# Two-layer transformer: linear and causal attention with two expert-routing stages

A Trainium2 kernel in raw Bass, and a series of changes to it. Each change is traced through the code, then its result is given.

The kernel software-pipelines 16 batches of 512 tokens through `x_phase` and `y_phase`, which each compute engine runs on its own queue; semaphores alone order the engines. Layer 0 uses linear attention scaled by `kv_scale`, with gated experts on PSUM banks `fa` and `facc`. Layer 1 computes causal softmax attention: `scores` by query fills `ba` so that `maxima` can put negated row maxima in `nm`, then `scores` by key adds `mask_k` and the maxima, and the scalar engine takes `Exp` into `probs`. `vp` carries the values with a column of ones for the denominators, and `KT` carries rows of ones that bring in the maxima. A last stage normalises the rows, picks tokens for 16 experts, and gathers and scatters them by indirect DMA.

## The inputs

The reference program's inputs, by name, type and shape:

~~~text
L0_attn_x: float32 [16, 512, 128]
L0_attn_Wq: float32 [128, 128]
L0_attn_bq: float32 [128]
L0_attn_Wk: float32 [128, 128]
L0_attn_bk: float32 [128]
L0_attn_Wv: float32 [128, 128]
L0_attn_bv: float32 [128]
L0_attn_Wo: float32 [128, 128]
L0_attn_bo: float32 [128]
L0_attn_m: float32 [16]
L0_ffn_gate_w: float32 [8, 128]
L0_ffn_gate_bias: float32 [8]
L0_ffn_w1: float32 [8, 128, 128]
L0_ffn_w3: float32 [8, 128, 128]
L0_ffn_w2: float32 [8, 128, 128]
L0_ffn_sw1: float32 [256, 128]
L0_ffn_sw3: float32 [256, 128]
L0_ffn_sw2: float32 [128, 256]
L1_attn_Wq: float32 [128, 128]
L1_attn_Wk: float32 [128, 128]
L1_attn_Wv: float32 [128, 128]
L1_attn_Wo: float32 [128, 128]
L1_ffn_norm_weight: float32 [128]
L1_ffn_router_weight: float32 [16, 128]
L1_ffn_router_bias: float32 [16]
L1_ffn_fc1_weight: float32 [16, 512, 128]
L1_ffn_fc1_bias: float32 [16, 512]
L1_ffn_fc2_weight: float32 [16, 128, 512]
L1_ffn_fc2_bias: float32 [16, 128]
~~~

## The kernel

This version passes the check below. Parts that the changes do not touch are left out, as marked.

~~~python
import numpy as np
import concourse.bass as bass
import concourse.mybir as mybir
from contextlib import ExitStack
F32, BF16, F16, I32, I16, U16 = (mybir.dt.float32, mybir.dt.bfloat16, mybir.dt.float16, mybir.dt.int32, mybir.dt.int16,
                                 mybir.dt.uint16)
ALU = mybir.AluOpType
ACT = mybir.ActivationFunctionType
X = mybir.AxisListType.X
P = 128
BATCH, SEQ, D = 16, 512, 128
Q = SEQ // P
TOK = BATCH * SEQ
TILES = TOK // P
HEADS, HD = 16, 8
E0, TOPK, SHARED = 8, 2, 2
U0 = E0 + SHARED
E1, FF = 16, 512
CAP = TOK // E1
FC = FF // P
CC = CAP // P
EPS = 1e-5
L2_EPS_SQ = 1e-24
SCALE = float(1.0 / np.sqrt(HD))
MASKED = -1.0e38
PARTS = 3
QK_ROWS = PARTS * PARTS * HD
MX_ROW = QK_ROWS
K_ROWS = QK_ROWS + PARTS
FILLS = HEADS // 2 * 5
ADDED = U0 - 1
ROW = D + E1
GJ = TILES // 8
def build_kernel(nc, a, out):
    ctx = ExitStack()
    with ctx:
        def sb(name, shape, dt=F32):
            return ctx.enter_context(nc.sbuf_tensor(name, shape, dt))
        early = ExitStack()
        def sb1(name, shape, dt=F32):
            return early.enter_context(nc.sbuf_tensor(name, shape, dt))
        def sem(name):
            return ctx.enter_context(nc.semaphore(name))
        qk_parts = nc.dram_tensor("qk_parts", (BATCH, 2, 2 * PARTS - 1, P, SEQ), BF16, kind="Internal").ap()
        xn_rows = nc.dram_tensor("xn_rows", (TOK, ROW), F32, kind="Internal").ap()
        out_rows = out.rearrange("b s d -> (b s) d")
        fa = [ctx.enter_context(nc.psum_tensor(f"fa{i}", [P, 512], F32)) for i in range(3)]
        facc = ctx.enter_context(nc.psum_tensor("facc", [P, 512], F32))
        ba = [ctx.enter_context(nc.psum_tensor(f"ba{i}", [P, 512], F32)) for i in range(3)]
        bo = ctx.enter_context(nc.psum_tensor("bo", [P, 512], F32))
# ... lines 51 to 130 left out
        QT = sb1("QT", [P, HEADS, SEQ], BF16)
        KT = sb1("KT", [P, HEADS, SEQ], BF16)
# ... lines 133 to 150 left out
        W = TOK // 8
# ... lines 152 to 160 left out
        def sb2(name, shape, dt=F32):
            return choice.enter_context(nc.sbuf_tensor(name, shape, dt))
        keys = sb2("keys", [P, W], I32)
        search = ExitStack()
        def sb3(name, shape, dt=F32):
            return search.enter_context(nc.sbuf_tensor(name, shape, dt))
# ... lines 167 to 181 left out
        LT = sb3("LT", [P, W])
# ... lines 183 to 218 left out
        S = {n: sem(n) for n in names}
        block = ctx.enter_context(nc.Block())
        FW, EW, BW = 16 * 11, 16 * 3, 16 * 7
        def apart(eng):
            eng.nop(nofuse=True)
        def bcast_rows(v, n):
            return v.rearrange("(o n) -> o n", o=1)[0].partition_broadcast(P)
# ... lines 226 to 246 left out
        def _(sp):
# ... lines 248 to 254 left out
            ):
                sp.dma_start(dst, src).then_inc(S["s_wfront"], 16)
            for dst, src in ((w1, "w1"), (w3, "w3"), (w2, "w2")):
                sp.dma_start(dst[:], a["L0_" + src]).then_inc(S["s_wexperts"], 16)
# ... lines 259 to 271 left out
            def back_dmas(b, half):
                if isinstance(b, int) and b == 0:
                    sp.wait_ge(S["s_pad"], 3)
                else:
                    sp.wait_ge(S["s_st"], FILLS * b - (1 - half) * FILLS // 2)
# ... lines 277 to 290 left out
            def row_dmas(b):
                sp.wait_ge(S["s_row"], b + 1)
                apart(sp)
                sp.dma_start(xn_rows[bass.ts(b, SEQ)].rearrange("(q p) c -> p q c", p=P)[:, :, 0:D], row[:]).then_inc(S["s_rowd"], 16)
            def residual_dmas(b):
                sp.wait_ge(S["s_x3"], b + 1)
                apart(sp)
                x3b = x3[:, b * Q:(b + 1) * Q] if isinstance(b, int) else x3[:, bass.ts(b, Q)]
                sp.dma_start(out_rows[bass.ts(b, SEQ)].rearrange("(q p) c -> p q c", p=P), x3b).then_inc(S["s_x3d"], 16)
            def load_x(b):
                sp.wait_ge(S["s_lnf"], b)
# ... lines 302 to 304 left out
            def both(step, b):
                step(b, 0)
                step(b, 1)
# ... lines 308 to 345 left out
            with sp.Fori(1, E1 // 2) as i:
                for k in range(2):
                    sp.wait_ge(S["s_ys"], 2 * i + k - 1)
                    apart(sp)
                    weights(2 * i + k, k)
            sp.wait_ge(S["s_sc"], 16 * CC * E1)
            sp.wait_ge(S["s_x3d"], 16 * BATCH)
        @block.gpsimd
        def _(pool):
            c = [0]
            def const(ins):
                c[0] += 1
                ins.then_inc(S["s_cst"], 1)
                pool.wait_ge(S["s_cst"], c[0])
            for t in (ident, identb):
                const(pool.memset(t[:], 0.0))
                const(pool.affine_select(t[:], t[:], [[-1, P]], ALU.not_equal, 1.0, base=0, channel_multiplier=1))
            const(pool.memset(mask_q[:], 0.0))
            last_ = mask_q[:, SEQ - P:]
            const(pool.affine_select(last_, last_, [[-1, P]], ALU.is_ge, MASKED, base=0, channel_multiplier=1))
            const(pool.memset(mask_k[:], 0.0))
            const(pool.affine_select(mask_k[:], mask_k[:], [[1, P]], ALU.is_ge, MASKED, base=0, channel_multiplier=-1))
            const(pool.memset(blockdiag[:], 1.0))
            const(pool.affine_select(blockdiag[:], blockdiag[:], [[-HD, HEADS], [0, HD]], ALU.is_ge, 0.0, base=0, channel_multiplier=1))
            const(pool.affine_select(blockdiag[:], blockdiag[:], [[HD, HEADS], [0, HD]], ALU.is_ge, 0.0, base=HD - 1, channel_multiplier=-1))
            const(pool.memset(below[:], 1.0))
            const(pool.affine_select(below[:], below[:], [[1, E0], [-1, E0]], ALU.is_ge, 0.0, base=-1, channel_multiplier=0))
            const(pool.iota(pcol[:], [[1, 1]], base=0, channel_multiplier=1, allow_small_or_imprecise_dtypes=True))
            const(pool.iota(tcol[:], [[1, 8], [8, GJ]], base=0, channel_multiplier=0, allow_small_or_imprecise_dtypes=True))
            pool.memset(mhalf[:], -0.5).then_inc(S["s_one"], 1)
            def power(dst, src, ready, done, count):
                pool.wait_ge(S[ready], count)
                pool.tensor_tensor(dst, src, mhalf[:, 0:src.shape[-1]], ALU.pow).then_inc(S[done], 1)
            def add_gated(f, e):
                pool.wait_ge(S["s_gd"], ADDED * f + e + 1)
                pool.wait_ge(S["s_x1g"], ADDED * f + e)
                pool.tensor_tensor(x1[:], x1[:], gd[:, e % 2], ALU.add).then_inc(S["s_x1g"], 1)
            def max_parts(b, half):
                heads = slice(half * HEADS // 2, (half + 1) * HEADS // 2)
                done = 6 * b + 3 * half
                pool.wait_ge(S["s_red"], FILLS * b + (half + 1) * FILLS // 2)
                apart(pool)
                pool.tensor_copy(nmp[:, half, :, 0], nm[:, :, heads]).then_inc(S["s_mstep"], 1)
                pool.wait_ge(S["s_mstep"], done + 1)
                apart(pool)
                pool.tensor_tensor(nmr[:, :, heads], nm[:, :, heads], nmp[:, half, :, 0], ALU.subtract).then_inc(S["s_mstep"], 1)
                pool.wait_ge(S["s_mstep"], done + 2)
                apart(pool)
                pool.tensor_copy(nmp[:, half, :, 1], nmr[:, :, heads]).then_inc(S["s_mstep"], 1)
                pool.wait_ge(S["s_mstep"], done + 3)
                apart(pool)
                pool.tensor_tensor(nmp[:, half, :, 2], nmr[:, :, heads], nmp[:, half, :, 1], ALU.subtract).then_inc(S["s_nmp"], 1)
            def choice_constants():
# ... lines 399 to 415 left out
                pool.wait_ge(S["s_ec"], 13)
                pool.tensor_tensor(digit_by[:], weight[:, :, None].to_broadcast([P, 8, 3]), sides[:, None, :].to_broadcast([P, 8, 3]), ALU.mult)\
                    .then_inc(S["s_ec"], 1)
                pool.wait_ge(S["s_ec"], 14)
# ... lines 420 to 426 left out
            def x_phase(f, b, t, g):
                for e in range(U0):
                    if b is not None and e == 6:
                        max_parts(b, 0)
                    if g is not None and e == 3:
                        power(f_rs[:, 0:Q], f_ve[:, 0:Q], "s_varf", "s_rsf", 2 * g + 1)
                    if g is not None and e == 5:
                        pool.wait_ge(S["s_x"], 16 * g + 16)
                        pool.wait_ge(S["s_wfront"], FW)
                        pool.wait_ge(S["s_x1"], g)
                        pool.tensor_tensor(xres[:], xin[:], b_o0[:, None, :].to_broadcast([P, Q, D]), ALU.add).then_inc(S["s_xres"], 1)
                    if f is not None and e >= 2:
                        add_gated(f, e - 2)
                if f is not None:
                    add_gated(f, E0)
                if b is not None:
                    max_parts(b, 1)
            def y_phase(b, f, r, t):
                if r is not None:
                    power(b_rs[:], b_ve[:], "s_varb", "s_rsb", r + 1)
                if r is not None:
                    for w in range(2):
                        pool.wait_ge(S["s_r1"], 2 * r + w + 1)
                        apart(pool)
                        pool.tensor_copy(qkp[:, w, 1], qkr[:, w]).then_inc(S["s_p2"], 1)
                        pool.wait_ge(S["s_p2"], 2 * r + w + 1)
                        pool.tensor_tensor(qkp[:, w, 2], qkr[:, w], qkp[:, w, 1], ALU.subtract).then_inc(S["s_p3"], 1)
                if t is not None:
                    power(t_rs[:], t_ve[:], "s_vart", "s_rst", 2 * t + 1)
                    power(t_rs2[:], t_ve[:], "s_vart", "s_rst", 2 * t + 2)
                if f is not None:
                    power(f_rs[:, 0:Q], f_ve[:, 0:Q], "s_varf", "s_rsf", 2 * f + 2)
                if isinstance(f, int) and f == 0:
                    choice_constants()
            looped(pool, x_phase, y_phase)
            pool.wait_ge(S["s_l1c"], BATCH)
            pool.wait_ge(S["s_rowd"], 16 * BATCH)
            pool.memset(ones[:], 1.0).then_inc(S["s_ec"], 1)
            pool.tensor_copy(tile_of[:], tcol[:, :, :, None].to_broadcast([P, 8, GJ, E1])).then_inc(S["s_ec"], 1)
            def gather(k, c):
                pool.indirect_dma_start(got[k % 2][:, c], None, xn_rows, bass.IndirectOffsetOnAxis(cur[k][:, c:c + 1], 0)).then_inc(S[f"s_got{k % 2}"], 16)
# ... lines 468 to 476 left out
            def pool_expert(e, k, more_rows=True):
# ... lines 478 to 485 left out
                pool.wait_ge(S["s_sc"], 16 * CC * e)
                apart(pool)
                for c in range(CC):
                    pool.indirect_dma_start(out_rows, bass.IndirectOffsetOnAxis(cur[k][:, c:c + 1], 0), contrib[k % 2][:, c], None,
# ... lines 490 to 495 left out
        def scores(pe, b, n, by_key):
            pair, f = divmod(n, 5)
            h = 2 * pair + (f // 2 if f < 4 else 0)
            bank = ba[n % 3]
            if f in (0, 2):
                groups = [(h, 3 if not by_key else 0, 0)]
            elif f in (1, 3):
                groups = [(h, 2, 0), (h, 0, 384)] if not by_key else [(h, 1, 0), (h, 3, 384)]
            else:
                groups = [(h, 1, 0), (h + 1, 1, 256)] if not by_key else [(h, 2, 0), (h + 1, 2, 256)]
            diagonal = []
            for head, blk, col in groups:
                first_ = not diagonal
                if by_key:
                    w = SEQ - blk * P
                    pe.matmul(bank[:, col:col + w], lhsT=KT[0:K_ROWS, head, blk * P:(blk + 1) * P],
                              rhs=QT[0:K_ROWS, head, blk * P:], start=first_, stop=False)
                    diagonal.append(col // P)
                else:
                    w = (blk + 1) * P
                    last = pe.matmul(bank[:, col:col + w], lhsT=QT[0:QK_ROWS, head, blk * P:(blk + 1) * P],
                                     rhs=KT[0:QK_ROWS, head, 0:w], start=first_, stop=len(groups) == 1)
                    diagonal.append((col + w) // P - 1)
            n_, step_ = len(diagonal), max(diagonal[-1] - diagonal[0], 1)
            blocks = bank[:].rearrange("p (n k) -> p n k", k=P)[:, diagonal[0]:diagonal[-1] + 1:step_]
            mask = mask_k if by_key else mask_q[:, SEQ - P:]
            if by_key or n_ > 1:
                last = pe.matmul(blocks, lhsT=identb[:], rhs=mask[:, None, :].to_broadcast([P, n_, P]), start=False, stop=True)
            last.then_inc(S["s_st" if by_key else "s_S"], 1)
        def down_bank(e):
            return facc if e % 2 else fa[2]
        def prob_block(h, blk):
            slot, k = (h // 2) % 3, h % 2
            if blk == 0:
                return probs[:, slot, 2 * k, :]
            if blk == 1:
                return probs[:, slot, 2 * k + 1, 0:384]
            if blk == 3:
                return probs[:, slot, 2 * k + 1, 384:512]
            return probs[:, slot, 4, 256 * k:256 * k + 256]
        @block.tensor
        def _(pe):
            def transposes(bank, src, done):
                for q in range(Q):
                    last = pe.transpose(bank[:, q * P:(q + 1) * P], src[:, q], ident[:])
                last.then_inc(S[done], 1)
            def f_turn_x(f):
                pe.wait_ge(S["s_lnf"], f + 1)
                pe.wait_ge(S["s_sil"], U0 * f)
                transposes(fa[0], f_n, "s_T1")
# ... lines 546 to 565 left out
            def f_kvo(f):
                pe.wait_ge(S["s_kvm"], f + 1)
                pe.matmul(fa[1][:, 0:D], lhsT=kvm[:], rhs=w_o0[:], start=True, stop=True).then_inc(S["s_kvo"], 1)
# ... lines 569 to 574 left out
            def f_turn_x1(f):
                pe.wait_ge(S["s_x1n"], f + 1)
                transposes(fa[0], f_n, "s_T2")
# ... lines 578 to 611 left out
            def r_q(r):
                pe.wait_ge(S["s_nT3"], r + 1)
                pe.matmul(facc[:], lhsT=w_qk[:, 0].rearrange("p d h -> p (d h)"), rhs=b_nT[:], start=True, stop=True).then_inc(S["s_q"], 1)
            def r_k(r):
                pe.wait_ge(S["s_r1"], 2 * r + 1)
                pe.matmul(facc[:], lhsT=w_qk[:, 1].rearrange("p d h -> p (d h)"), rhs=b_nT[:], start=True, stop=True).then_inc(S["s_k"], 1)
# ... lines 618 to 622 left out
            def t_turn(t):
                pe.wait_ge(S["s_norm"], 4 * t + 4)
                transposes(bo, ao, "s_aTt")
# ... lines 626 to 644 left out
            T_STEPS = {1: t_turn, 2: t_out}
# ... lines 646 to 661 left out
            def x_phase(f, b, t, g):
                def fill(n):
                    if b is None:
                        return
                    if n == 0:
                        pe.wait_ge(S["s_qk0"], 16 * 2 * PARTS * (b + 1))
                        pe.wait_ge(S["s_exp"], FILLS * b)
                    if n == FILLS // 2:
                        pe.wait_ge(S["s_qk1"], 16 * 2 * PARTS * (b + 1))
                    if n >= 3:
                        pe.wait_ge(S["s_red"], FILLS * b + n - 2)
                    scores(pe, b, n, False)
                if isinstance(f, int) and f == 0:
                    pe.wait_ge(S["s_wexperts"], EW)
                fill(0)
                if f is not None:
                    up(f, 0)
                fill(1)
                if f is not None:
                    up3(f, 0)
                if t is not None:
                    turn_outputs(t, 3)
                fill(2)
                for e in range(U0):
                    fills = iter(fills_of[e])
                    def next_fill():
                        n = next(fills, None)
                        if n is not None:
                            fill(n)
                    next_fill()
                    if f is not None and e + 1 < U0:
                        up(f, e + 1)
                    next_fill()
                    next_fill()
                    if f is not None and e + 1 < U0:
                        up3(f, e + 1)
                    if t is not None and e in T_STEPS:
                        T_STEPS[e](t)
                    if f is not None and e > 0:
                        down(f, e - 1)
                    next_fill()
                    if b is not None and e == 7:
                        turn_maxima(b, 0)
                if g is not None:
                    f_turn_x(g)
                if f is not None:
                    down(f, U0 - 1)
            def y_phase(b, f, r, t):
# ... lines 710 to 736 left out
                def if_b(step, *args):
                    if b is not None:
                        step(b, *args)
                def if_f(step, *args):
                    if f is not None:
                        step(f, *args)
                def if_r(step):
                    if r is not None:
                        step(r)
                def if_t(step, *args):
                    if t is not None:
                        step(t, *args)
# ... lines 749 to 786 left out
                outputs(3)
            pe.wait_ge(S["s_wfront"], FW)
            pe.wait_ge(S["s_one"], 1)
            looped(pe, x_phase, y_phase)
            pe.wait_ge(S["s_gj"], 1)
# ... lines 792 to 794 left out
            def across(col, pattern, src, ready, n, done):
                pe.wait_ge(S[ready], n)
                pe.matmul(fa[2][:, col:col + src.shape[-1]], lhsT=pattern[:], rhs=src[:], start=True, stop=True).then_inc(S[done], 1)
# ... lines 798 to 852 left out
        def _(act):
            def copy(dst, src, ready, n, done):
                act.wait_ge(S[ready], n)
                act.activation(dst, src, ACT.Copy).then_inc(S[done], 1)
            act.wait_ge(S["s_wfront"], FW)
            act.activation(inv_scaling[:], m_b[:], ACT.Exp, scale=-1.0).then_inc(S["s_scal"], 1)
            act.wait_ge(S["s_scal"], 3)
            act.activation(inv_scaling[:], inv_scaling[:], ACT.Exp, scale=-float(np.log(SEQ))).then_inc(S["s_scal"], 1)
            def x_phase(f, b, t, g):
                if f is not None:
                    act.activation(warm[:], m_b[:, 0:1], ACT.Silu)
                for e in range(U0):
                    if f is not None:
                        act.wait_ge(S["s_h1"], U0 * f + e + 1)
                        act.wait_ge(S["s_hh"], U0 * f + max(e - 1, 0))
                        act.activation(sil[:, e % 2], fa[0][:], ACT.Silu).then_inc(S["s_sil"], 1)
                    if f is not None and e >= 2:
                        if e == 2:
                            act.wait_ge(S["s_gates"], f + 1)
                        act.wait_ge(S["s_ym"], U0 * f + e - 1)
                        act.wait_ge(S["s_x1g"], ADDED * f + max(e - 3, 0))
                        for q in range(Q):
                            last = act.activation(gd[:, e % 2, q], down_bank(e - 2)[:, q * D:(q + 1) * D], ACT.Copy, scale=gates[:, q, e - 2:e - 1])
                        last.then_inc(S["s_gd"], 1)
                    if t is not None:
                        if e == 1:
                            copy(b_nT[:], bo[:], "s_aTt", t + 1, "s_aT")
                    if b is not None and e == 8:
                        copy(nmT[:, 0], bo[:].bitcast(BF16)[0:PARTS * HEADS // 2, 0:SEQ], "s_nmt", 2 * b + 1, "s_nmT")
                if f is not None:
                    act.wait_ge(S["s_x1g"], ADDED * f + ADDED - 2)
                    copy(gd[:, E0 % 2], down_bank(E0)[:].rearrange("p (q d) -> p q d", q=Q), "s_ym", U0 * f + E0 + 1, "s_gd")
                if g is not None:
                    copy(f_nT[:], fa[0][:], "s_T1", g + 1, "s_nT1")
            def y_phase(b, f, r, t):
                def exps(first, last):
                    if b is None:
                        return
                    for n in range(first, last + 1):
                        pair, f_ = divmod(n, 5)
                        act.wait_ge(S["s_st"], FILLS * b + n + 1)
                        if f_ == 0:
                            act.wait_ge(S["s_pv"], 4 * b + max(pair - 1, 0) // 2)
                        act.activation(probs[:, pair % 3, f_], ba[n % 3][:], ACT.Exp, scale=SCALE).then_inc(S["s_exp"], 1)
                if b is not None:
                    act.activation(warm[:], m_b[:, 0:1], ACT.Exp, scale=0.0)
                exps(0, 4)
                if b is not None:
                    copy(nmT[:, 1], bo[:].bitcast(BF16)[0:PARTS * HEADS // 2, 0:SEQ], "s_nmt", 2 * b + 2, "s_nmT")
                if r is not None:
                    copy(b_nT[:], facc[:], "s_T3", r + 1, "s_nT3")
                exps(5, 5)
                if f is not None:
                    act.wait_ge(S["s_kvqe"], Q * f + Q)
                    act.activation(sq[:].rearrange("p q (w d) -> p q w d", w=2), kvq[:].rearrange("p q (w d) -> p q w d", w=3)[:, :, 0:3:2],
                                   ACT.Square).then_inc(S["s_sq"], 1)
                exps(6, 7)
                if r is not None:
                    act.wait_ge(S["s_qkw"], 48 * r)
                    copy(qkp[:, 0, 0], facc[:], "s_q", r + 1, "s_p1")
                exps(8, 14)
                if r is not None:
                    copy(qkp[:, 1, 0], facc[:], "s_k", r + 1, "s_p1")
                exps(15, 19)
                if f is not None:
                    copy(qnT[:], fa[0][:], "s_qT", f + 1, "s_qnT")
                exps(20, 24)
                if f is not None:
                    copy(kvo[:], fa[1][:, 0:D], "s_kvo", f + 1, "s_kvoc")
                exps(25, 29)
                if t is not None:
                    act.wait_ge(S["s_T4"], t + 1)
                    act.activation(rowT[:], facc[:], ACT.Copy, scale=norm_col[:]).then_inc(S["s_nT4"], 1)
                exps(30, 36)
                if f is not None:
                    copy(f_nT[:], fa[0][:], "s_T2", f + 1, "s_nT2")
                exps(37, 39)
                if f is not None:
                    act.wait_ge(S["s_lgx"], f + 1)
                    act.activation(sc[:], lg[:], ACT.Exp).then_inc(S["s_exf"], 1)
                if r is not None:
                    act.wait_ge(S["s_pv"], 4 * r)
                    copy(vp[:, :, :, 0:HD], facc[:].rearrange("p (q h d) -> p q h d", q=Q, h=HEADS), "s_v", r + 1, "s_vp")
# ... lines 936 to 971 left out
        def _(dve):
            class Steps:
                def __init__(self, name, per_batch):
                    self.sem, self.per, self.n, self.b, self.paired = S[name], per_batch, 0, 0, False
                def start(self, b):
                    assert self.n in (0, self.per), self.n
                    self.b, self.n = b, 0
                def __call__(self, ins, wait=True):
                    self.n += 1
                    ins.then_inc(self.sem, 1)
                    if wait:
                        dve.wait_ge(self.sem, self.b * self.per + self.n)
                        apart(dve)
                def last(self):
                    dve.wait_ge(self.sem, self.b * self.per + self.n)
                    apart(dve)
                def halves(self, op):
                    for half in range(2):
                        if self.paired or half:
                            dve.wait_ge(self.sem, self.b * self.per + self.n - 1)
                            apart(dve)
                        self.n += 1
                        op(slice(half * Q // 2, (half + 1) * Q // 2)).then_inc(self.sem, 1)
                    self.paired = True
                def join(self):
                    self.paired = False
                    dve.wait_ge(self.sem, self.b * self.per + self.n)
                    apart(dve)
            fc, rc, tc = Steps("s_fc", 59), Steps("s_rstep", 8), Steps("s_tc", 11)
            def stats(step, x, st, mv):
                for q in range(Q):
                    step(dve.bn_stats(st[:, q], x[:, q]), q == Q - 1)
                for q in range(Q):
                    step(dve.bn_aggr(mv[:, q], st[:, q]), q == Q - 1)
            def center(dst, x, mv, rs, done):
                for q in range(Q):
                    last = dve.tensor_scalar(dst(q), x[:, q], mv[:, q, 0:1], rs[:, q:q + 1], ALU.subtract, ALU.mult)
                last.then_inc(S[done], 1)
            dve.memset(vp[:], 0.0).then_inc(S["s_pad"], 1)
            dve.memset(KT[64:96], 1.0).then_inc(S["s_pad"], 1)
            dve.wait_ge(S["s_pad"], 2)
            dve.memset(vp[:, :, :, HD:HD + 1], 1.0).then_inc(S["s_pad"], 1)
            dve.wait_ge(S["s_wfront"], FW)
            dve.wait_ge(S["s_scal"], 1)
            dve.tensor_scalar(inv_scaling[:], inv_scaling[:], 1.0, None, ALU.add).then_inc(S["s_scal"], 1)
            dve.wait_ge(S["s_scal"], 2)
            dve.reciprocal(inv_scaling[:], inv_scaling[:]).then_inc(S["s_scal"], 1)
            dve.wait_ge(S["s_scal"], 4)
            dve.wait_ge(S["s_one"], 1)
            dve.tensor_tensor(kv_scale[:], blockdiag[:], inv_scaling[:, :, None].to_broadcast([P, HEADS, HD]), ALU.mult).then_inc(S["s_scal"], 1)
            dve.wait_ge(S["s_scal"], 5)
            def f_norm(f):
                fc.start(f)
                dve.wait_ge(S["s_x"], 16 * f + 16)
                stats(fc, xin, f_st, f_mv)
                dve.tensor_scalar(f_ve[:, 0:Q], f_mv[:, :, 1], EPS, None, ALU.add).then_inc(S["s_varf"], 1)
            def f_center(f):
                dve.wait_ge(S["s_rsf"], 2 * f + 1)
                center(lambda q: f_n[:, q], xin, f_mv, f_rs, "s_lnf")
            def f_bias(f, half):
                for q in range(2 * half, 2 * half + 2):
                    dve.wait_ge(S["s_kvq"], Q * f + q + 1)
                    dve.tensor_tensor(kvq[:, q], fa[(q + 1) % 3][:, 0:3 * D], b_kvq[:], ALU.add).then_inc(S["s_kvqe"], 1)
            def f_l2(f):
                dve.wait_ge(S["s_sq"], f + 1)
                fc.halves(lambda q: dve.tensor_reduce(n2[:, q], sq[:, q].rearrange("p q (g d) -> p (q g) d", d=HD), X, ALU.add))
                fc.halves(lambda q: dve.tensor_scalar(n2[:, q], n2[:, q], L2_EPS_SQ, None, ALU.max))
                fc.halves(lambda q: dve.tensor_scalar(rn[:, q].bitcast(I32), n2[:, q].bitcast(I32), -0.5, float(0x5F3759DF), ALU.mult, ALU.add))
                f_newton(1)
# ... lines 1041 to 1045 left out
            def f_scale(f):
                f_newton(2)
                fc.join()
                for w in range(2):
                    heads = kvq[:, :, 2 * w * D:(2 * w + 1) * D].rearrange("p q (h d) -> p q h d", d=HD)
                    last = dve.tensor_tensor(heads, heads, rn[:, :, w * HEADS:(w + 1) * HEADS, None].to_broadcast([P, Q, HEADS, HD]), ALU.mult)
                last.then_inc(S["s_kqn"], 1)
            def f_kvm(f):
                dve.wait_ge(S["s_kvt"], f + 1)
                dve.tensor_tensor(kvm[:], fa[2][:, 0:P], kv_scale[:].rearrange("p h d -> p (h d)"), ALU.mult).then_inc(S["s_kvm"], 1)
            def f_x1(f):
                dve.wait_ge(S["s_at0"], f + 1)
# ... lines 1058 to 1065 left out
            def f_logits(f):
                dve.wait_ge(S["s_lgm"], f + 1)
                dve.tensor_copy(lg[:], fa[1][:, 0:Q * E0].rearrange("p (q e) -> p q e", q=Q)).then_inc(S["s_lge"], 1)
                dve.wait_ge(S["s_lge"], f + 1)
                fc(dve.tensor_reduce(lm[:], lg[:], X, ALU.max))
                dve.tensor_tensor(lg[:], lg[:], lm[:, :, None].to_broadcast([P, Q, E0]), ALU.subtract).then_inc(S["s_lgx"], 1)
            def f_gates(f):
                dve.wait_ge(S["s_exf"], f + 1)
                bc = lambda t, q: t[:, q, :, None].to_broadcast([P, Q // 2, E0, E0])
                fc.halves(lambda q: dve.tensor_reduce(ls[:, q], sc[:, q], X, ALU.add))
                fc.halves(lambda q: dve.reciprocal(ls[:, q], ls[:, q]))
                fc.halves(lambda q: dve.tensor_tensor(sc[:, q], sc[:, q], ls[:, q, None].to_broadcast([P, Q // 2, E0]), ALU.mult))
                fc.halves(lambda q: dve.tensor_tensor(bs[:, q], sc[:, q], gate_b[:, None, :].to_broadcast([P, Q // 2, E0]), ALU.add))
                others = lambda q: bs[:, q, None, :].to_broadcast([P, Q // 2, E0, E0])
                fc.halves(lambda q: dve.tensor_tensor(eq[:, q], others(q), bc(bs, q), ALU.is_equal))
                fc.halves(lambda q: dve.tensor_tensor(gt[:, q], others(q), bc(bs, q), ALU.is_gt))
            def f_rank(f):
                fc.halves(lambda q: dve.tensor_tensor(eq[:, q], eq[:, q], below[:, None].to_broadcast([P, Q // 2, E0, E0]), ALU.mult))
                fc.halves(lambda q: dve.tensor_tensor(gt[:, q], gt[:, q], eq[:, q], ALU.add))
                fc.halves(lambda q: dve.tensor_reduce(rank[:, q], gt[:, q], X, ALU.add))
                fc.join()
                dve.scalar_tensor_tensor(gates[:], rank[:], TOPK - 0.5, sc[:], ALU.is_lt, ALU.mult).then_inc(S["s_gates"], 1)
            def product(f, e):
                dve.wait_ge(S["s_sil"], U0 * f + e + 1)
                dve.wait_ge(S["s_h3"], U0 * f + e + 1)
                dve.wait_ge(S["s_ym"], U0 * f + max(e - 1, 0))
                dve.tensor_tensor(hh[:, e % 2], sil[:, e % 2], fa[1][:], ALU.mult).then_inc(S["s_hh"], 1)
            def maxima(b, n):
                pair, f = divmod(n, 5)
                h, bank = 2 * pair + (f // 2 if f < 4 else 0), ba[n % 3]
                dve.wait_ge(S["s_S"], FILLS * b + n + 1)
                if f in (0, 2):
                    apart(dve)
                    last = dve.tensor_tensor_reduce(bank[:], bank[:], mask_q[:], -1.0, -MASKED, ALU.add, ALU.min, nm[:, 3, h:h + 1])
                elif f in (1, 3):
                    dve.tensor_reduce(nm[:, 2, h:h + 1], bank[:, 0:384], X, ALU.max, negate=True)
                    last = dve.tensor_reduce(nm[:, 0, h:h + 1], bank[:, 384:512], X, ALU.max, negate=True)
                else:
                    last = dve.tensor_reduce(nm[:, 1, h:h + 2], bank[:].rearrange("p (h k) -> p h k", h=2), X, ALU.max, negate=True)
                last.then_inc(S["s_red"], 1)
            def norm(b, k):
                dve.wait_ge(S["s_tr"], 4 * b + k + 1)
                o4 = bo[:].rearrange("p (q j r) -> p q j r", q=Q, j=4)
                dve.reciprocal(rden[:], o4[:, :, :, HD]).then_inc(S["s_rden"], 1)
                dve.wait_ge(S["s_rden"], 4 * b + k + 1)
                dve.tensor_tensor(ao[:, :, 4 * k * HD:4 * (k + 1) * HD].rearrange("p q (j d) -> p q j d", d=HD),
                                  o4[:, :, :, 0:HD], rden[:, :, :, None].to_broadcast([P, Q, 4, HD]), ALU.mult).then_inc(S["s_norm"], 1)
            def x3_of(b):
                return x3[:, b * Q:(b + 1) * Q] if isinstance(b, int) else x3[:, bass.ts(b, Q)]
            def t_x3(t):
                dve.wait_ge(S["s_wo"], t + 1)
                x3t = x3_of(t)
                dve.tensor_tensor(x3t, bo[:].rearrange("p (q d) -> p q d", q=Q), x3t, ALU.add).then_inc(S["s_x3"], 1)
            def t_stats(t):
                tc.start(t)
                dve.wait_ge(S["s_x3"], t + 1)
                apart(dve)
                stats(tc, x3_of(t), t_st, t_mv)
                dve.tensor_scalar(t_ve[:], t_mv[:, :, 1], EPS, None, ALU.add).then_inc(S["s_vart"], 1)
# ... lines 1125 to 1134 left out
            def t_logits(t):
                dve.wait_ge(S["s_l1"], t + 1)
                lb = logits_flat[:, t * Q:(t + 1) * Q] if isinstance(t, int) else logits_flat[:, bass.ts(t, Q)]
                dve.tensor_tensor(lb, facc[:, 0:Q * E1].rearrange("p (q e) -> p q e", q=Q),
                                  router_b[:, None, :].to_broadcast([P, Q, E1]), ALU.add).then_inc(S["s_l1c"], 1)
            def x_phase(f, b, t, g):
                if b is not None:
                    for n in range(first):
                        maxima(b, n)
                if t is not None:
                    norm(t, 3)
                for e in range(U0):
                    if f is not None:
                        product(f, e)
                    if t is not None and e == 3:
                        t_x3(t)
                    if g is not None and e == 2:
                        f_norm(g)
                    if g is not None and e == 8:
                        f_center(g)
                    if b is not None:
                        for n in fills_of[e]:
                            maxima(b, n)
                if f is not None:
                    dve.wait_ge(S["s_ym"], U0 * f + U0)
                    dve.wait_ge(S["s_x1g"], ADDED * f + ADDED)
                    dve.tensor_tensor(x3_of(f), facc[:].rearrange("p (q d) -> p q d", q=Q), x1[:], ALU.add).then_inc(S["s_x2"], 1)
            def r_norm(r):
                rc.start(r)
                if isinstance(r, int) and r == 0:
                    dve.wait_ge(S["s_wback"], BW)
                    for w, t in enumerate((w_q1, w_k1)):
                        dve.tensor_copy(w_qk[:, w], t[:].rearrange("p (h d) -> p d h", d=HD)).then_inc(S["s_wqk"], 1)
                dve.wait_ge(S["s_x2"], r + 1)
                apart(dve)
                stats(rc, x3_of(r), b_st, b_mv)
                dve.tensor_scalar(b_ve[:], b_mv[:, :, 1], EPS, None, ALU.add).then_inc(S["s_varb"], 1)
            def r_center(r):
                dve.wait_ge(S["s_rsb"], r + 1)
                center(lambda q: b_n[:, q], x3_of(r), b_mv, b_rs, "s_lnb")
            def r_rest(r, w):
                dve.wait_ge(S["s_p1"], 2 * r + w + 1)
                dve.tensor_tensor(qkr[:, w], facc[:], qkp[:, w, 0], ALU.subtract).then_inc(S["s_r1"], 1)
            def outputs(b, k):
                dve.wait_ge(S["s_pv"], 4 * b + k + 1)
                dve.tensor_copy(oT[:], bo[:]).then_inc(S["s_oT"], 1)
            def y_phase(b, f, r, t, rest=False):
                def if_b(step, k):
                    if b is not None:
                        step(b, k)
                def if_f(step, *w):
                    if f is not None:
                        step(f, *w)
                def if_r(step, *w):
                    if r is not None:
                        step(r, *w)
                def if_t(step):
                    if t is not None:
                        step(t)
                if not rest:
                    if_r(r_norm)
                    if_f(f_bias, 0)
                    if_r(r_center)
                    if_f(f_bias, 1)
                    return
                fc.b = f
                if_f(f_l2)
                if_r(r_rest, 0)
                if_f(f_scale)
                if_b(outputs, 0)
                if_r(r_rest, 1)
                if_t(t_stats)
                if_b(norm, 0)
                if_f(f_kvm)
                if_t(t_square)
                if_t(t_row)
                if_b(outputs, 1)
                if_b(norm, 1)
                if_f(f_x1)
                if_b(outputs, 2)
                if_t(t_logits)
                if_b(norm, 2)
                if_f(f_logits)
                if_f(f_gates)
                if_f(f_rank)
                if_b(outputs, 3)
            def y_whole(b, f, r, t):
                y_phase(b, f, r, t)
                y_phase(b, f, r, t, True)
            x_phase(None, None, None, 0)
            y_whole(None, 0, None, None)
            x_phase(0, None, None, 1)
            y_whole(None, 1, 0, None)
            x_phase(1, 0, None, 2)
            y_whole(0, 2, 1, None)
            x_phase(2, 1, 0, 3)
            y_phase(1, 3, 2, 0)
            with dve.Fori(2, BATCH - 2) as i:
                y_phase(i - 1, i + 1, i, i - 2, True)
                x_phase(i + 1, i, i - 1, i + 2)
                y_phase(i, i + 2, i + 1, i - 1)
            n = BATCH - 1
            y_phase(n - 2, n, n - 1, n - 3, True)
            x_phase(n, n - 1, n - 2, None)
            y_whole(n - 1, None, n, n - 2)
            x_phase(None, n, n - 1, None)
# ... lines 1241 to 1248 left out
            gs.start(0)
            gs(dve.tensor_reduce(gmax[:], logits_flat[:], X, ALU.max))
            dve.tensor_tensor(gates1[:], logits_flat[:], gmax[:, :, None].to_broadcast([P, TILES, E1]), ALU.subtract).then_inc(S["s_g1x"], 1)
            ks = Steps("s_keys", 5)
            ks.start(0)
# ... lines 1254 to 1265 left out
            def next_base(key, i):
                sr(dve.scalar_tensor_tensor(base3[:], sides[:], key[:], ahead[:, i], ALU.mult, ALU.add))
# ... lines 1268 to 1284 left out
            def set_targets():
                dve.tensor_scalar(targets[:, 0:2], sides[:, 0:2], target[:], None, ALU.mult).then_inc(S["s_set"], 1)
                dve.tensor_scalar(targets[:, 2:3], target[:], 2.0, -float(TOK), ALU.mult, ALU.add).then_inc(S["s_set"], 1)
# ... lines 1288 to 1343 left out
            gs(dve.scalar_tensor_tensor(gsum[:], gsum[:], 0.0, gsum[:], ALU.is_le, ALU.add))
            dve.reciprocal(gsum[:], gsum[:]).then_inc(S["s_gn"], 1)
            dve.wait_ge(S["s_gn"], 1)
            dve.tensor_tensor(gates1[:], gates1[:], gsum[:, :, None].to_broadcast([P, TILES, E1]), ALU.mult).then_inc(S["s_gn"], 1)
            dve.wait_ge(S["s_list"], 1)
            for q, bank in enumerate([ba[0], ba[1], ba[2], bo]):
                dve.tensor_tensor(diag[:, q], bank[:, 0:P].rearrange("p (w l e) -> p w l e", w=2, e=4),
                                  own4[:, None, None, :].to_broadcast([P, 2, 16, 4]), ALU.mult).then_inc(S["s_diag"], 1)
            dve.wait_ge(S["s_diag"], 4)
            dve.wait_ge(S["s_ec"], 22)
# ... lines 1354 to 1364 left out
            dve.tensor_tensor(idx_quad[:], fa[2][:, 0:256].rearrange("p (x l c) -> p x c l", l=4, c=CC),
                              own4[:, None, None, :].to_broadcast([P, E1, CC, 4]), ALU.mult).then_inc(S["s_lists"], 1)
            dve.wait_ge(S["s_lists"], 1)
            dve.tensor_reduce(idx_pc[:], idx_quad[:], X, ALU.add).then_inc(S["s_lists"], 1)
            def dve_expert(e, k, refill=True):
# ... lines 1370 to 1377 left out
                if not isinstance(e, int) or e >= 2:
                    dve.wait_ge(S["s_sc"], 16 * CC * (e - 1))
                    apart(dve)
                dve.tensor_tensor(contrib[k % 2][:], ysum[k % 2][:], gate[k % 2][:, :, None].to_broadcast([P, CC, D]), ALU.mult).then_inc(S["s_con"], 1)
                if refill:
                    dve.wait_ge(S["s_sc"], 16 * CC * e)
# ... lines 1384 to 1417 left out
def kernel(**inputs):
# ... lines 1419 to 1422 left out
    a = {n: nc.dram_tensor("in_" + n, v.shape, mybir.dt.from_np(v.dtype), kind="ExternalInput").ap() for n, v in arrays.items()}
    out = nc.dram_tensor("out", (BATCH, SEQ, D), F32, kind="ExternalOutput").ap()
# ... lines 1425 to 1428 left out
~~~

## The check

Each version is built for the chip and then run in the instruction-level simulator with its race detector on. The run must end, and the outputs must be finite and agree with the reference within bounds. A version can fail by a data race (a PSUM bank conflict among them), a semaphore race, a deadlock, NaN or inf, wrong values, a read of memory that it has not written, or a refusal by the build. The simulator fills memory that was never written with NaN and refuses most reads of bytes that still belong to an earlier tile.

## Change 1, to the kernel above

~~~diff
--- before.py
+++ after.py
@@ -514,12 +514,12 @@
                 else:
                     w = (blk + 1) * P
                     last = pe.matmul(bank[:, col:col + w], lhsT=QT[0:QK_ROWS, head, blk * P:(blk + 1) * P],
-                                     rhs=KT[0:QK_ROWS, head, 0:w], start=first_, stop=len(groups) == 1)
+                                     rhs=KT[0:QK_ROWS, head, 0:w], start=first_ or f < 4, stop=f < 4)
                     diagonal.append((col + w) // P - 1)
             n_, step_ = len(diagonal), max(diagonal[-1] - diagonal[0], 1)
             blocks = bank[:].rearrange("p (n k) -> p n k", k=P)[:, diagonal[0]:diagonal[-1] + 1:step_]
             mask = mask_k if by_key else mask_q[:, SEQ - P:]
-            if by_key or n_ > 1:
+            if by_key or f == 4:
                 last = pe.matmul(blocks, lhsT=identb[:], rhs=mask[:, None, :].to_broadcast([P, n_, P]), start=False, stop=True)
             last.then_inc(S["s_st" if by_key else "s_S"], 1)
         def down_bank(e):
~~~

In the by-query scores, the change makes each matmul for `f < 4` its own start-and-stop group and keeps the mask matmul only for `f == 4` and by-key scores. Two things are to be checked: whether the first group's scores in `bank` survive the second matmul's `start`, and whether the maxima that `maxima` takes for `f in (1, 3)` remain valid softmax shifts.

For `f in (1, 3)` the by-query `groups` are `[(h, 2, 0), (h, 0, 384)]`, so the first matmul writes columns 0 to 383 of `bank` and the second 384 to 511. The Trainium skill's "PSUM — Partial Sum Buffer" says that a start clears the written bits of the 2 KiB bank, not the data. The second start leaves the first scores in place, and no accumulating matmul follows, since the mask matmul now runs only by key or for `f == 4`. There the flags remain start, neither, then `stop=True`. Matmuls complete in program order, so `s_S` on the second covers both.

`maxima` then reduces unmasked blocks, so `nm` covers a superset of the visible keys. By-key scores add this one shift per query against the ones rows of `KT`, and still add `mask_k`. Up to rounding, exponents of visible keys stay at or below zero, and `norm` divides by the ones-column sum, so the shift cancels. With `SCALE` at 0.354, underflow needs a raw gap near 247 between eight-term products of projections of layer-normalised rows.

Verdict: it passes the check.

Result: the version passed the check.

## Change 2, on top of change 1

~~~diff
--- before.py
+++ after.py
@@ -373,6 +373,7 @@
             const(pool.iota(pcol[:], [[1, 1]], base=0, channel_multiplier=1, allow_small_or_imprecise_dtypes=True))
             const(pool.iota(tcol[:], [[1, 8], [8, GJ]], base=0, channel_multiplier=0, allow_small_or_imprecise_dtypes=True))
             pool.memset(mhalf[:], -0.5).then_inc(S["s_one"], 1)
+            pool.wait_ge(S["s_one"], 1)
             def power(dst, src, ready, done, count):
                 pool.wait_ge(S[ready], count)
                 pool.tensor_tensor(dst, src, mhalf[:, 0:src.shape[-1]], ALU.pow).then_inc(S[done], 1)
@@ -442,6 +443,11 @@
                 if b is not None:
                     max_parts(b, 1)
             def y_phase(b, f, r, t):
+                if isinstance(f, int) and f == 0:
+                    pool.memset(vp[:], 0.0).then_inc(S["s_pad"], 1)
+                    pool.memset(KT[64:96], 1.0).then_inc(S["s_pad"], 1)
+                    pool.wait_ge(S["s_pad"], 2)
+                    pool.memset(vp[:, :, :, HD:HD + 1], 1.0).then_inc(S["s_pad"], 1)
                 if r is not None:
                     power(b_rs[:], b_ve[:], "s_varb", "s_rsb", r + 1)
                 if r is not None:
@@ -1007,19 +1013,6 @@
                 for q in range(Q):
                     last = dve.tensor_scalar(dst(q), x[:, q], mv[:, q, 0:1], rs[:, q:q + 1], ALU.subtract, ALU.mult)
                 last.then_inc(S[done], 1)
-            dve.memset(vp[:], 0.0).then_inc(S["s_pad"], 1)
-            dve.memset(KT[64:96], 1.0).then_inc(S["s_pad"], 1)
-            dve.wait_ge(S["s_pad"], 2)
-            dve.memset(vp[:, :, :, HD:HD + 1], 1.0).then_inc(S["s_pad"], 1)
-            dve.wait_ge(S["s_wfront"], FW)
-            dve.wait_ge(S["s_scal"], 1)
-            dve.tensor_scalar(inv_scaling[:], inv_scaling[:], 1.0, None, ALU.add).then_inc(S["s_scal"], 1)
-            dve.wait_ge(S["s_scal"], 2)
-            dve.reciprocal(inv_scaling[:], inv_scaling[:]).then_inc(S["s_scal"], 1)
-            dve.wait_ge(S["s_scal"], 4)
-            dve.wait_ge(S["s_one"], 1)
-            dve.tensor_tensor(kv_scale[:], blockdiag[:], inv_scaling[:, :, None].to_broadcast([P, HEADS, HD]), ALU.mult).then_inc(S["s_scal"], 1)
-            dve.wait_ge(S["s_scal"], 5)
             def f_norm(f):
                 fc.start(f)
                 dve.wait_ge(S["s_x"], 16 * f + 16)
@@ -1098,8 +1091,10 @@
                     apart(dve)
                     last = dve.tensor_tensor_reduce(bank[:], bank[:], mask_q[:], -1.0, -MASKED, ALU.add, ALU.min, nm[:, 3, h:h + 1])
                 elif f in (1, 3):
-                    dve.tensor_reduce(nm[:, 2, h:h + 1], bank[:, 0:384], X, ALU.max, negate=True)
-                    last = dve.tensor_reduce(nm[:, 0, h:h + 1], bank[:, 384:512], X, ALU.max, negate=True)
+                    apart(dve)
+                    dve.tensor_tensor_reduce(bank[:, 0:384], bank[:, 0:384], mask_q[:, P:], -1.0, -MASKED, ALU.add, ALU.min, nm[:, 2, h:h + 1])
+                    last = dve.tensor_tensor_reduce(bank[:, 384:512], bank[:, 384:512], mask_q[:, SEQ - P:], -1.0, -MASKED, ALU.add, ALU.min,
+                                                    nm[:, 0, h:h + 1])
                 else:
                     last = dve.tensor_reduce(nm[:, 1, h:h + 2], bank[:].rearrange("p (h k) -> p h k", h=2), X, ALU.max, negate=True)
                 last.then_inc(S["s_red"], 1)
@@ -1192,10 +1187,10 @@
                     if t is not None:
                         step(t)
                 if not rest:
+                    if_f(f_bias, 0)
                     if_r(r_norm)
-                    if_f(f_bias, 0)
+                    if_f(f_bias, 1)
                     if_r(r_center)
-                    if_f(f_bias, 1)
                     return
                 fc.b = f
                 if_f(f_l2)
@@ -1222,6 +1217,15 @@
                 y_phase(b, f, r, t)
                 y_phase(b, f, r, t, True)
             x_phase(None, None, None, 0)
+            dve.wait_ge(S["s_wfront"], FW)
+            dve.wait_ge(S["s_scal"], 1)
+            dve.tensor_scalar(inv_scaling[:], inv_scaling[:], 1.0, None, ALU.add).then_inc(S["s_scal"], 1)
+            dve.wait_ge(S["s_scal"], 2)
+            dve.reciprocal(inv_scaling[:], inv_scaling[:]).then_inc(S["s_scal"], 1)
+            dve.wait_ge(S["s_scal"], 4)
+            dve.wait_ge(S["s_one"], 1)
+            dve.tensor_tensor(kv_scale[:], blockdiag[:], inv_scaling[:, :, None].to_broadcast([P, HEADS, HD]), ALU.mult).then_inc(S["s_scal"], 1)
+            dve.wait_ge(S["s_scal"], 5)
             y_whole(None, 0, None, None)
             x_phase(0, None, None, 1)
             y_whole(None, 1, 0, None)
~~~

The change moves the `vp` and `KT` fills to gpsimd, defers the `kv_scale` setup, masks in `maxima` for `f in (1, 3)`, and issues each `f_bias` half earlier. Two things are to be checked: whether `f_bias(f, 1)` can complete without anything that waits on `r_center`, and whether the `vp` and `KT` fills are ordered before every later access to those buffers.

`f_bias(f, 1)` waits on `s_kvq`, reads `fa[(q + 1) % 3]` and `b_kvq`, and writes `kvq`. `r_center` waits on `s_rsb` and writes `b_n`, which `f_bias` never names. In the first y-phase, `y_whole(None, 0, None, None)`, `r` is None and `if_r` issues nothing, so the new order does not matter there.

In that same first y-phase gpsimd issues the fills. `pool.memset(vp[:], 0.0)` spans 128 partitions, and `pool.memset(KT[64:96], 1.0)` follows it directly; the only wait, for `s_pad` at 2, stands after both. The Trainium skill's "GPSIMD Engine Reference" says that consecutive Pool instructions are no barrier between the Q7 cores: each core starts the next instruction once its own sixteen-partition share is done.

Core k serves partitions 16k to 16k + 15 of every instruction, counted from its operand's own start, so in the `vp` fill, which starts at partition 0, partitions 64 to 79 are core 4's share. Counted from the `KT` fill's own start at partition 64, its first share, core 0's, is again 64 to 79. Core 0 can write `KT` there while core 4 still writes `vp`. The buffers differ, but two cores write the same partitions with no completion wait between them, which is a race.

Verdict: it fails with a data race.

Result: the version failed with a data race.

~~~text
RaceCondition: Serialization hazard (Pool instruction with Q7 core 4 writing SBUF partitions 64-79 then Pool instruction with Q7 core 0 writing SBUF partitions 64-79): the earlier instruction is Pool instruction #24 and engine Pool is only synchronized with Pool instructions through #21 when the current instruction issues; two Q7 cores both reading, or both writing, the same 16 SBUF partitions at the same time can corrupt data and hang the Pool engine (seen on trn2 hardware). Make the Pool engine wait for the earlier instruction's completion before it issues the current one.
Earlier instruction:
I-439 :  PL Memset out=[dt.float32@vp_set:[[2048, 128], [1, 2048]]] mode=Const constant=0  update:S[s_pad]++1
Current instruction:
I-440 :  PL Memset out=[dt.bfloat16@KT_set+524288:[[8192, 32], [1, 8192]]] mode=Const constant=16256  update:S[s_pad]++1
~~~

## Change 3, to the kernel above

~~~diff
--- before.py
+++ after.py
@@ -442,6 +442,12 @@
                 if b is not None:
                     max_parts(b, 1)
             def y_phase(b, f, r, t):
+                if isinstance(f, int) and f == 0:
+                    pool.memset(vp[:], 0.0).then_inc(S["s_pad"], 1)
+                    pool.wait_ge(S["s_pad"], 1)
+                    pool.memset(KT[64:96], 1.0).then_inc(S["s_pad"], 1)
+                    pool.wait_ge(S["s_pad"], 2)
+                    pool.memset(vp[:, :, :, HD:HD + 1], 1.0).then_inc(S["s_pad"], 1)
                 if r is not None:
                     power(b_rs[:], b_ve[:], "s_varb", "s_rsb", r + 1)
                 if r is not None:
@@ -1007,19 +1013,6 @@
                 for q in range(Q):
                     last = dve.tensor_scalar(dst(q), x[:, q], mv[:, q, 0:1], rs[:, q:q + 1], ALU.subtract, ALU.mult)
                 last.then_inc(S[done], 1)
-            dve.memset(vp[:], 0.0).then_inc(S["s_pad"], 1)
-            dve.memset(KT[64:96], 1.0).then_inc(S["s_pad"], 1)
-            dve.wait_ge(S["s_pad"], 2)
-            dve.memset(vp[:, :, :, HD:HD + 1], 1.0).then_inc(S["s_pad"], 1)
-            dve.wait_ge(S["s_wfront"], FW)
-            dve.wait_ge(S["s_scal"], 1)
-            dve.tensor_scalar(inv_scaling[:], inv_scaling[:], 1.0, None, ALU.add).then_inc(S["s_scal"], 1)
-            dve.wait_ge(S["s_scal"], 2)
-            dve.reciprocal(inv_scaling[:], inv_scaling[:]).then_inc(S["s_scal"], 1)
-            dve.wait_ge(S["s_scal"], 4)
-            dve.wait_ge(S["s_one"], 1)
-            dve.tensor_tensor(kv_scale[:], blockdiag[:], inv_scaling[:, :, None].to_broadcast([P, HEADS, HD]), ALU.mult).then_inc(S["s_scal"], 1)
-            dve.wait_ge(S["s_scal"], 5)
             def f_norm(f):
                 fc.start(f)
                 dve.wait_ge(S["s_x"], 16 * f + 16)
@@ -1222,6 +1215,15 @@
                 y_phase(b, f, r, t)
                 y_phase(b, f, r, t, True)
             x_phase(None, None, None, 0)
+            dve.wait_ge(S["s_wfront"], FW)
+            dve.wait_ge(S["s_scal"], 1)
+            dve.tensor_scalar(inv_scaling[:], inv_scaling[:], 1.0, None, ALU.add).then_inc(S["s_scal"], 1)
+            dve.wait_ge(S["s_scal"], 2)
+            dve.reciprocal(inv_scaling[:], inv_scaling[:]).then_inc(S["s_scal"], 1)
+            dve.wait_ge(S["s_scal"], 4)
+            dve.wait_ge(S["s_one"], 1)
+            dve.tensor_tensor(kv_scale[:], blockdiag[:], inv_scaling[:, :, None].to_broadcast([P, HEADS, HD]), ALU.mult).then_inc(S["s_scal"], 1)
+            dve.wait_ge(S["s_scal"], 5)
             y_whole(None, 0, None, None)
             x_phase(0, None, None, 1)
             y_whole(None, 1, 0, None)
~~~

The change moves the `vp` and `KT` fills from the vector queue to gpsimd's `y_phase` and moves the `inv_scaling` and `kv_scale` setup after the first vector `x_phase`. Two things are to be checked: whether the `vp` and `KT` fills are ordered before every later access, and whether the `mhalf` memset is ordered by a semaphore before the first `power` reads it.

Gpsimd fills `vp[:]`, waits for `s_pad` at 1, fills `KT[64:96]`, waits for 2, then fills the ones column of `vp`. `back_dmas` for batch 0 waits for `s_pad` at 3. The scalar engine's `copy` into `vp[:, :, :, 0:HD]` follows its wait on `s_k`; `r_k` waits on `s_r1`, and `r_rest` follows `r_center`, which waits on `s_rsb` from a `power` issued after `s_pad` reached 2. These accesses are ordered after the fills of the bytes they touch.

`pool.memset(mhalf[:], -0.5)` increments `s_one`, and no gpsimd line ahead of the first `power` waits for it. The first reader is the `power` of `f_rs` with `g` = 0, whose only wait is `s_varf` at 1. `f_norm(0)` raises `s_varf` inside the vector queue's `x_phase(None, None, None, 0)`.

In the kernel above, that queue passed `dve.wait_ge(S["s_one"], 1)` before this phase, so `s_varf` carried the order to gpsimd. The wait now stands after the phase, and `s_varf` reaches 1 with no link to the memset. Each core reads only its own partitions, but queue order does not show the fill complete, so the read of `mhalf` races its write.

Verdict: it fails with a data race.

Result: the version failed with a data race.

~~~text
RaceCondition: Single-core race (core 0)
READ(mhalf) without proper synchronization with prior op WRITE(mhalf) which is Pool instruction #21, but this READ is only synchronized with Pool instructions through #20.
Prior Instruction I-431 :  PL Memset wait:S[s_cst]>=15 out=[dt.float32@mhalf_set:[[128, 128], [1, 128]]] mode=Const constant=3204448256  update:S[s_one]++1
Current Instruction I-433 :  PL TensorTensor wait:S[s_varf]>=1 out=[dt.float32@f_rs_set:[[4, 128], [1, 4]]] in=[dt.float32@f_ve_set:[[4, 128], [1, 4]], dt.float32@mhalf_set:[[128, 128], [1, 4]]] op=AluOpType.pow  update:S[s_rsf]++1
~~~

## Change 4, to the kernel above

~~~diff
--- before.py
+++ after.py
@@ -373,6 +373,7 @@
             const(pool.iota(pcol[:], [[1, 1]], base=0, channel_multiplier=1, allow_small_or_imprecise_dtypes=True))
             const(pool.iota(tcol[:], [[1, 8], [8, GJ]], base=0, channel_multiplier=0, allow_small_or_imprecise_dtypes=True))
             pool.memset(mhalf[:], -0.5).then_inc(S["s_one"], 1)
+            pool.wait_ge(S["s_one"], 1)
             def power(dst, src, ready, done, count):
                 pool.wait_ge(S[ready], count)
                 pool.tensor_tensor(dst, src, mhalf[:, 0:src.shape[-1]], ALU.pow).then_inc(S[done], 1)
@@ -1098,8 +1099,10 @@
                     apart(dve)
                     last = dve.tensor_tensor_reduce(bank[:], bank[:], mask_q[:], -1.0, -MASKED, ALU.add, ALU.min, nm[:, 3, h:h + 1])
                 elif f in (1, 3):
-                    dve.tensor_reduce(nm[:, 2, h:h + 1], bank[:, 0:384], X, ALU.max, negate=True)
-                    last = dve.tensor_reduce(nm[:, 0, h:h + 1], bank[:, 384:512], X, ALU.max, negate=True)
+                    apart(dve)
+                    dve.tensor_tensor_reduce(bank[:, 0:384], bank[:, 0:384], mask_q[:, P:], -1.0, -MASKED, ALU.add, ALU.min, nm[:, 2, h:h + 1])
+                    last = dve.tensor_tensor_reduce(bank[:, 384:512], bank[:, 384:512], mask_q[:, SEQ - P:], -1.0, -MASKED, ALU.add, ALU.min,
+                                                    nm[:, 0, h:h + 1])
                 else:
                     last = dve.tensor_reduce(nm[:, 1, h:h + 2], bank[:].rearrange("p (h k) -> p h k", h=2), X, ALU.max, negate=True)
                 last.then_inc(S["s_red"], 1)
@@ -1222,6 +1225,15 @@
                 y_phase(b, f, r, t)
                 y_phase(b, f, r, t, True)
             x_phase(None, None, None, 0)
+            dve.wait_ge(S["s_wfront"], FW)
+            dve.wait_ge(S["s_scal"], 1)
+            dve.tensor_scalar(inv_scaling[:], inv_scaling[:], 1.0, None, ALU.add).then_inc(S["s_scal"], 1)
+            dve.wait_ge(S["s_scal"], 2)
+            dve.reciprocal(inv_scaling[:], inv_scaling[:]).then_inc(S["s_scal"], 1)
+            dve.wait_ge(S["s_scal"], 4)
+            dve.wait_ge(S["s_one"], 1)
+            dve.tensor_tensor(kv_scale[:], blockdiag[:], inv_scaling[:, :, None].to_broadcast([P, HEADS, HD]), ALU.mult).then_inc(S["s_scal"], 1)
+            dve.wait_ge(S["s_scal"], 5)
             y_whole(None, 0, None, None)
             x_phase(0, None, None, 1)
             y_whole(None, 1, 0, None)
~~~

The change adds a gpsimd wait on `s_one`, gives `maxima` masked reductions for `f in (1, 3)`, and inserts the `inv_scaling` and `kv_scale` sequence after the first vector `x_phase`. Two things are to be checked: whether `nm` is right when `mask_q` is added to the scores the matmuls leave in `bank`, and whether `kv_scale` holds the intended factor when `f_kvm` reads it.

For `f in (1, 3)`, `scores` still adds the mask by matmul to blocks 2 and 3 of `bank`, so masked entries hold about -1e38. The new reductions add `mask_q[:, P:]` to columns 0 to 383 and `mask_q[:, SEQ - P:]` to 384 to 511, whose masked blocks are the same two. Masked entries become about -2e38, inside fp32 range, and +2e38 after the factor -1.0. The minimum starts at 1e38 and every row has a visible key, so `nm` is still the negated visible maximum.

The earlier setup stays. Its five increments, two `Exp`, the add, the reciprocal and the product, bring `s_scal` to 5, and the vector queue waits for 5 before `x_phase(None, None, None, 0)`.

The inserted waits for 1, 2, 4 and 5 are then all met already. The second add writes `inv_scaling`, and `dve.reciprocal(inv_scaling[:], inv_scaling[:])` passes its wait for 2 without that add's increment. Program order does not make a same-engine read after a write safe on the vector engine, so this read races the write. A second fault follows: no further `Exp` rewrites `inv_scaling`, so `kv_scale` would also hold the wrong factor.

Verdict: it fails with a data race.

Result: the version failed with a data race.

~~~text
RaceCondition: Single-core race (core 0)
READ(inv_scaling) without proper synchronization with prior op WRITE(inv_scaling) which is DVE instruction #20, but this READ is only synchronized with DVE instructions through #15.
Prior Instruction I-5275 : DVE TensorScalarPtr wait:S[s_scal]>=1 out=[dt.float32@inv_scaling_set:[[16, 128], [1, 16]]] in=[dt.float32@inv_scaling_set:[[16, 128], [1, 16]], 1] op0=AluOpType.add reverse0=False op1=AluOpType.bypass reverse1=False apply_transpose=False is_tensor_scalar_addr=False is_scalar_tensor_tensor=False is_tensor_tensor_scan=False negate_second_output=False  update:S[s_scal]++1
Current Instruction I-5277 : DVE Reciprocal wait:S[s_scal]>=2 out=[dt.float32@inv_scaling_set:[[16, 128], [1, 16]]] in=[dt.float32@inv_scaling_set:[[16, 128], [1, 16]]]  update:S[s_scal]++1
~~~

## Change 5, on top of change 1

~~~diff
--- before.py
+++ after.py
@@ -373,6 +373,7 @@
             const(pool.iota(pcol[:], [[1, 1]], base=0, channel_multiplier=1, allow_small_or_imprecise_dtypes=True))
             const(pool.iota(tcol[:], [[1, 8], [8, GJ]], base=0, channel_multiplier=0, allow_small_or_imprecise_dtypes=True))
             pool.memset(mhalf[:], -0.5).then_inc(S["s_one"], 1)
+            pool.wait_ge(S["s_one"], 1)
             def power(dst, src, ready, done, count):
                 pool.wait_ge(S[ready], count)
                 pool.tensor_tensor(dst, src, mhalf[:, 0:src.shape[-1]], ALU.pow).then_inc(S[done], 1)
@@ -442,6 +443,13 @@
                 if b is not None:
                     max_parts(b, 1)
             def y_phase(b, f, r, t):
+                if isinstance(f, int) and f == 0:
+                    pool.memset(vp[:], 0.0).then_inc(S["s_pad"], 1)
+                    pool.wait_ge(S["s_pad"], 1)
+                    pool.memset(KT[64:96], 1.0).then_inc(S["s_pad"], 1)
+                    pool.wait_ge(S["s_pad"], 2)
+                    pool.memset(vp[:, :, :, HD:HD + 1], 1.0).then_inc(S["s_pad"], 1)
+                    pool.wait_ge(S["s_pad"], 3)
                 if r is not None:
                     power(b_rs[:], b_ve[:], "s_varb", "s_rsb", r + 1)
                 if r is not None:
@@ -1007,19 +1015,6 @@
                 for q in range(Q):
                     last = dve.tensor_scalar(dst(q), x[:, q], mv[:, q, 0:1], rs[:, q:q + 1], ALU.subtract, ALU.mult)
                 last.then_inc(S[done], 1)
-            dve.memset(vp[:], 0.0).then_inc(S["s_pad"], 1)
-            dve.memset(KT[64:96], 1.0).then_inc(S["s_pad"], 1)
-            dve.wait_ge(S["s_pad"], 2)
-            dve.memset(vp[:, :, :, HD:HD + 1], 1.0).then_inc(S["s_pad"], 1)
-            dve.wait_ge(S["s_wfront"], FW)
-            dve.wait_ge(S["s_scal"], 1)
-            dve.tensor_scalar(inv_scaling[:], inv_scaling[:], 1.0, None, ALU.add).then_inc(S["s_scal"], 1)
-            dve.wait_ge(S["s_scal"], 2)
-            dve.reciprocal(inv_scaling[:], inv_scaling[:]).then_inc(S["s_scal"], 1)
-            dve.wait_ge(S["s_scal"], 4)
-            dve.wait_ge(S["s_one"], 1)
-            dve.tensor_tensor(kv_scale[:], blockdiag[:], inv_scaling[:, :, None].to_broadcast([P, HEADS, HD]), ALU.mult).then_inc(S["s_scal"], 1)
-            dve.wait_ge(S["s_scal"], 5)
             def f_norm(f):
                 fc.start(f)
                 dve.wait_ge(S["s_x"], 16 * f + 16)
@@ -1098,8 +1093,10 @@
                     apart(dve)
                     last = dve.tensor_tensor_reduce(bank[:], bank[:], mask_q[:], -1.0, -MASKED, ALU.add, ALU.min, nm[:, 3, h:h + 1])
                 elif f in (1, 3):
-                    dve.tensor_reduce(nm[:, 2, h:h + 1], bank[:, 0:384], X, ALU.max, negate=True)
-                    last = dve.tensor_reduce(nm[:, 0, h:h + 1], bank[:, 384:512], X, ALU.max, negate=True)
+                    apart(dve)
+                    dve.tensor_tensor_reduce(bank[:, 0:384], bank[:, 0:384], mask_q[:, P:], -1.0, -MASKED, ALU.add, ALU.min, nm[:, 2, h:h + 1])
+                    last = dve.tensor_tensor_reduce(bank[:, 384:512], bank[:, 384:512], mask_q[:, SEQ - P:], -1.0, -MASKED, ALU.add, ALU.min,
+                                                    nm[:, 0, h:h + 1])
                 else:
                     last = dve.tensor_reduce(nm[:, 1, h:h + 2], bank[:].rearrange("p (h k) -> p h k", h=2), X, ALU.max, negate=True)
                 last.then_inc(S["s_red"], 1)
@@ -1222,6 +1219,15 @@
                 y_phase(b, f, r, t)
                 y_phase(b, f, r, t, True)
             x_phase(None, None, None, 0)
+            dve.wait_ge(S["s_wfront"], FW)
+            dve.wait_ge(S["s_scal"], 1)
+            dve.tensor_scalar(inv_scaling[:], inv_scaling[:], 1.0, None, ALU.add).then_inc(S["s_scal"], 1)
+            dve.wait_ge(S["s_scal"], 2)
+            dve.reciprocal(inv_scaling[:], inv_scaling[:]).then_inc(S["s_scal"], 1)
+            dve.wait_ge(S["s_scal"], 4)
+            dve.wait_ge(S["s_one"], 1)
+            dve.tensor_tensor(kv_scale[:], blockdiag[:], inv_scaling[:, :, None].to_broadcast([P, HEADS, HD]), ALU.mult).then_inc(S["s_scal"], 1)
+            dve.wait_ge(S["s_scal"], 5)
             y_whole(None, 0, None, None)
             x_phase(0, None, None, 1)
             y_whole(None, 1, 0, None)
~~~

The change moves the `vp` and `KT` fills to gpsimd with a wait after each, defers the `kv_scale` setup, adds an `s_one` wait, and masks in `maxima` for `f in (1, 3)`. Two things are to be checked: whether the `mask_q` slices match the columns of `bank` they are added to, and whether the fills are ordered before every later access to `vp` and `KT`.

In the version it starts from, `f in (1, 3)` leaves raw scores: block 2 in columns 0 to 383 of `bank`, block 0 in 384 to 511. `mask_q` is zero except in its last 128 columns. `mask_q[:, P:]` is 384 wide and puts those on columns 256 to 383, the diagonal of block 2; `mask_q[:, SEQ - P:]` covers block 0. The factor -1.0 and the minimum give the negated visible maximum, and `f == 4` keeps its mask matmul.

Gpsimd waits for `s_pad` at 1, 2 and 3 after the fills, so no two Q7 cores write the same partitions at once. `back_dmas` for batch 0 waits for 3, and the `s_rsb` that `r_center` needs comes from a later `power`, so the scalar engine's copy into `vp`, behind `s_r1` and `s_k`, follows.

The deferred setup runs once, so `s_scal` counts 1 to 5 and each wait meets its own producer before `f_kvm`. The first vector `x_phase` waits on `s_x`, `s_rsf` and its own `s_fc`, none of which needs the scalar engine, held at `s_scal` 3. Gpsimd's wait on `s_one` precedes every read of `mhalf`.

Verdict: it passes the check.

Result: the version passed the check.
